# A change to a kernel

A Trainium2 kernel in Tile for eight cores. Each change is traced through the code before it is run; then its result is given, and at the end why.

## The reference

~~~python
import numpy as np
import jax
import jax.numpy as jnp
def _softmax(x, axis=-1):
    return jax.nn.softmax(x, axis=axis)
def _gelu(x):
    return jax.nn.gelu(x, approximate=True)
def _silu(x):
    return jax.nn.silu(x)
def _sigmoid(x):
    return jax.nn.sigmoid(x)
def _layernorm(x, axis=-1, eps=1e-05):
    m = jnp.mean(x, axis=axis, keepdims=True)
    v = jnp.var(x, axis=axis, keepdims=True)
    return (x - m) / jnp.sqrt(v + eps)
def _scatter_add(tgt, idx, src, axis=0):
    return tgt.at[idx].add(src)
def _segment_sum(src, seg, n):
    return jax.ops.segment_sum(src, seg, n)
kernel_name = 'mk_adaln_ffn_d1_seqx_r4_7fd389'
def setup_float32(seed: int=0):
    np.random.seed(seed)
    _w = jnp.asarray
    def _rec_inputs():
        import jax
        import jax.numpy as jnp
        _rk = jax.random.key(0)
        x = 7.22e-05 + 1 * jax.random.normal(jax.random.fold_in(_rk, 1), (16, 256, 512), jnp.float32)
        _lenS = 256 - jax.random.randint(jax.random.fold_in(_rk, 7), (16,), 0, max(1, 256 // 4) + 1, jnp.int32)
        _lenS2 = 256 - jax.random.randint(jax.random.fold_in(_rk, 8), (16,), 0, max(1, 256 // 4) + 1, jnp.int32)
        cond_2048 = jax.random.bernoulli(jax.random.fold_in(_rk, 11), 0.8975, (16, 512)).astype(jnp.float32)
        return (x, cond_2048)
    x, cond_2048 = _rec_inputs()
    def _L0_cond_setup():
        import jax, jax.numpy as jnp
        import numpy as np
        import math
        D_MODEL = 256
        NUM_HEAD = 16
        NEG_INF = -1e+30
        key = jax.random.key(0)
        k_x, k_m, k_q, k_k, k_v = jax.random.split(key, 5)
        B, C, T = (4, D_MODEL, 512)
        x = jax.random.normal(k_x, (B, C, T), dtype=jnp.float32)
        mask = (jax.random.uniform(k_m, (B, T)) < 0.9).astype(jnp.float32)
        limit = math.sqrt(6.0 / (C + C))
        Wq = jax.random.uniform(k_q, (C, C), minval=-limit, maxval=limit, dtype=jnp.float32)
        Wk = jax.random.uniform(k_k, (C, C), minval=-limit, maxval=limit, dtype=jnp.float32)
        Wv = jax.random.uniform(k_v, (C, C), minval=-limit, maxval=limit, dtype=jnp.float32)
        b = jnp.zeros((1,), dtype=jnp.float32)
        return {'x': x, 'mask': mask, 'Wq': Wq, 'Wk': Wk, 'Wv': Wv, 'b': b}
    _L0_cond_all = _L0_cond_setup()
    _L0_cond_in = {k: v for k, v in _L0_cond_all.items() if k in ('Wq', 'Wk', 'Wv', 'b')}
    del _L0_cond_all
    def _L0_ffn_setup():
        import jax, jax.numpy as jnp
        import numpy as np
        GROUP_SIZE = 64
        def ternary_quant(w_fp32, g=GROUP_SIZE):
            w = w_fp32.astype(jnp.bfloat16)
            w_g = w.reshape(-1, g)
            scale = jnp.clip(jnp.mean(jnp.abs(w_g), axis=-1, keepdims=True), 1e-08, None)
            q = jnp.clip(jnp.round(w_g / scale), -1, 1)
            w_hat = (q * scale).reshape(w.shape)
            return w + jax.lax.stop_gradient(w_hat - w)
        def rms_norm(x):
            eps = jnp.finfo(x.dtype).eps.astype(jnp.float32)
            xf = x.astype(jnp.float32)
            inv = jax.lax.rsqrt(jnp.mean(xf * xf, axis=-1, keepdims=True) + eps)
            return (xf * inv).astype(x.dtype)
        key = jax.random.key(0)
        k1, k2, k3 = jax.random.split(key, 3)
        B, S, D = (2, 512, 512)
        H = 4 * D
        x = jax.random.normal(k1, (B, S, D), dtype=jnp.float32).astype(jnp.bfloat16)
        w_gate_up = jax.random.normal(k2, (2 * H, D), dtype=jnp.float32) * 0.02
        w_proj = jax.random.normal(k3, (D, H), dtype=jnp.float32) * 0.02
        return {'x': x, 'w_gate_up': w_gate_up, 'w_proj': w_proj}
    _L0_ffn_all = _L0_ffn_setup()
    _L0_ffn_in = {k: v for k, v in _L0_ffn_all.items() if k in ('w_gate_up', 'w_proj')}
    del _L0_ffn_all
    return {'x': x, 'cond_2048': cond_2048, 'L0_cond_Wq': _L0_cond_in['Wq'], 'L0_cond_Wk': _L0_cond_in['Wk'], 'L0_cond_Wv': _L0_cond_in['Wv'], 'L0_cond_b': _L0_cond_in['b'], 'L0_ffn_w_gate_up': _L0_ffn_in['w_gate_up'], 'L0_ffn_w_proj': _L0_ffn_in['w_proj']}
def reference_float32(x, cond_2048, L0_cond_Wq, L0_cond_Wk, L0_cond_Wv, L0_cond_b, L0_ffn_w_gate_up, L0_ffn_w_proj):
    import jax
    import jax.numpy as jnp
    def _L0_cond_ref(x, mask, Wq, Wk, Wv, b):
        import jax, jax.numpy as jnp
        import numpy as np
        import math
        D_MODEL = 256
        NUM_HEAD = 16
        NEG_INF = -1e+30
        B, C, T = x.shape
        H = NUM_HEAD
        Dh = C // H
        def proj(W):
            y = jnp.einsum('oc,bct->bto', W, x)
            return y.reshape(B, T, H, Dh).transpose(0, 2, 1, 3)
        Q, K, V = (proj(Wq), proj(Wk), proj(Wv))
        att = jnp.einsum('bhqd,bhkd->bhqk', Q, K) * (1.0 / math.sqrt(Dh))
        att = att + b[0]
        m = mask[:, None, None, :]
        att = att * m + (1.0 - m) * NEG_INF
        att = jax.nn.softmax(att, axis=-1)
        y = jnp.einsum('bhqk,bhkd->bhqd', att, V)
        y = y.transpose(0, 2, 1, 3).reshape(B, T, C)
        return y.transpose(0, 2, 1)
    def _L0_ffn_ref(x, w_gate_up, w_proj):
        import jax, jax.numpy as jnp
        import numpy as np
        GROUP_SIZE = 64
        def ternary_quant(w_fp32, g=GROUP_SIZE):
            w = w_fp32.astype(jnp.bfloat16)
            w_g = w.reshape(-1, g)
            scale = jnp.clip(jnp.mean(jnp.abs(w_g), axis=-1, keepdims=True), 1e-08, None)
            q = jnp.clip(jnp.round(w_g / scale), -1, 1)
            w_hat = (q * scale).reshape(w.shape)
            return w + jax.lax.stop_gradient(w_hat - w)
        def rms_norm(x):
            eps = jnp.finfo(x.dtype).eps.astype(jnp.float32)
            xf = x.astype(jnp.float32)
            inv = jax.lax.rsqrt(jnp.mean(xf * xf, axis=-1, keepdims=True) + eps)
            return (xf * inv).astype(x.dtype)
        wq_gu = ternary_quant(w_gate_up)
        gu = jnp.einsum('bsd,hd->bsh', x, wq_gu)
        gate, up = jnp.split(gu, 2, axis=-1)
        h = jax.nn.silu(gate) * up
        hn = rms_norm(h)
        wq_p = ternary_quant(w_proj)
        return jnp.einsum('bsh,dh->bsd', hn, wq_p)
    x = x + _L0_ffn_ref(_L0_cond_ref(x, cond_2048, L0_cond_Wq, L0_cond_Wk, L0_cond_Wv, L0_cond_b), L0_ffn_w_gate_up, L0_ffn_w_proj)
    return x
_drawn_inputs = setup_float32
def setup_float32(seed=0):
    import zlib
    import numpy as np
    out = dict(_drawn_inputs(seed))
    spreads = {}
    factors = {}
    for name, (base, spread) in spreads.items():
        noise = np.random.default_rng([zlib.crc32(name.encode()), seed]).standard_normal(out[name].shape)
        drawn = base * np.exp(spread * noise) if base else spread * noise
        out[name] = jnp.asarray(drawn.astype(out[name].dtype))
    for name, factor in factors.items():
        out[name] = (out[name] * factor).astype(out[name].dtype)
    return out
def setup_inputs():
    return {k: jnp.asarray(v).astype(jnp.bfloat16) for k, v in setup_float32(0).items()}
def reference(**inputs):
    out = reference_float32(**{k: v.astype(jnp.float32) for k, v in inputs.items()})
    return jax.tree.map(lambda v: v.astype(jnp.bfloat16), out)
~~~

## The kernel

This version passes the check below.

~~~python
import concourse.tile as tile
import concourse.bass as bass
from concourse import mybir
from concourse.masks import make_identity
BF = mybir.dt.bfloat16
F32 = mybir.dt.float32
I32 = mybir.dt.int32
U16 = mybir.dt.uint16
AF = mybir.ActivationFunctionType
ALU = mybir.AluOpType
AX = mybir.AxisListType
GROUP = [list(range(8))]
EPS = 1.1920928955078125e-07
SAFE = 300.0
def input_shard_spec():
    c = ("core_a", "core_b", "hbm")
    return {
        "x": (c, None, None),
        "cond_2048": (c, None),
        "L0_ffn_w_gate_up": (c, None),
        "L0_ffn_w_proj": (None, c),
    }
def kernel(tc, ins, outs):
    nc = tc.nc
    out = outs[0]
    x, cond = ins["x"], ins["cond_2048"]
    with tc.sbuf_pool(name="cs", bufs=1) as cs, \
         tc.sbuf_pool(name="wk", bufs=2) as wk, \
         tc.psum_pool(name="ps3", bufs=1) as ps3, \
         tc.psum_pool(name="ps1", bufs=2) as ps1, \
         tc.psum_pool(name="psV", bufs=1) as psV, \
         tc.psum_pool(name="psG", bufs=2) as psG, \
         tc.manual_schedule():
        wqkv = cs.tile([128, 3, 2, 256], BF, name="wqkv")
        xt = cs.tile([128, 4, 512], BF, name="xt")
        wg = cs.tile([128, 3072], BF, name="wg")
        mr = cs.tile([2, 512], BF, name="mr")
        xr = x[:, :, :].rearrange("b (k p) t -> p b k t", p=128)
        wsrc = ins["L0_ffn_w_gate_up"][:, :].rearrange("(a p) d -> p a d", p=128)
        wdst = wg[:, 0:2048].rearrange("p (a d) -> p a d", a=4)
        nc.scalar.dma_start(out=wqkv[:, 1, 0], in_=ins["L0_cond_Wk"][0:128, :])
        nc.scalar.dma_start(out=mr[:], in_=cond[:, :])
        nc.sync.dma_start(out=wqkv[:, 0, 0], in_=ins["L0_cond_Wq"][0:128, :])
        nc.sync.dma_start(out=xt[:, 0:2], in_=xr[:, 0])
        nc.sync.dma_start(out=wdst[:, 0:2], in_=wsrc[:, 0:2])
        for i, n in enumerate(("L0_cond_Wq", "L0_cond_Wk")):
            nc.sync.dma_start(out=wqkv[:, i, 1], in_=ins[n][128:256, :])
        nc.sync.dma_start(out=wqkv[:, 2], in_=ins["L0_cond_Wv"][:, :].rearrange("(a p) c -> p a c", p=128))
        nc.sync.dma_start(out=wdst[:, 2:4], in_=wsrc[:, 2:4])
        nc.sync.dma_start(out=xt[:, 2:4], in_=xr[:, 1])
        nc.sync.dma_start(out=wg[:, 2048:3072].rearrange("p (a d) -> p a d", a=4),
                          in_=ins["L0_ffn_w_proj"][:, :].rearrange("(a p) d -> p a d", p=128))
        warm = cs.tile([128, 512], BF, name="warm")
        nc.vector.memset(warm[:], 0.0)
        one = cs.tile([128, 1], F32, name="one")
        nc.vector.memset(one[:], 1.0)
        ones_bf = cs.tile([128, 1], BF, name="ones_bf")
        nc.vector.memset(ones_bf[:], 1.0)
        mhalf = cs.tile([128, 1], F32, name="mhalf")
        nc.vector.memset(mhalf[:], -0.5)
        tdum = cs.tile([128, 1], F32, name="tdum")
        nc.scalar.activation(tdum[:], one[:], AF.Exp)
        ident = cs.tile([128, 128], BF, name="ident")
        make_identity(nc, ident[:])
        pidx = cs.tile([128, 1], I32, name="pidx")
        nc.gpsimd.iota(pidx[:], pattern=[[0, 1]], base=0, channel_multiplier=1)
        jidx = cs.tile([128, 128], I32, name="jidx")
        nc.gpsimd.iota(jidx[:], pattern=[[1, 128]], base=0, channel_multiplier=0)
        ph = cs.tile([128, 1], I32, name="ph")
        nc.vector.tensor_scalar(ph[:], pidx[:], 4, None, op0=ALU.arith_shift_right)
        par = cs.tile([128, 1], I32, name="par")
        nc.vector.tensor_scalar(par[:], ph[:], 1, None, op0=ALU.bitwise_and)
        jh = cs.tile([128, 128], I32, name="jh")
        nc.vector.tensor_scalar(jh[:], jidx[:], 4, None, op0=ALU.arith_shift_right)
        phf = cs.tile([128, 1], F32, name="phf")
        nc.vector.tensor_copy(phf[:], ph[:])
        eo = cs.tile([128, 2], F32, name="eo")
        nc.vector.tensor_scalar(eo[:, 0:1], par[:], 0, None, op0=ALU.is_equal)
        nc.vector.tensor_scalar(eo[:, 1:2], par[:], 1, None, op0=ALU.is_equal)
        bdiag = cs.tile([128, 128], F32, name="bdiag")
        nc.vector.tensor_scalar(bdiag[:], jh[:], phf[:, 0:1], None, op0=ALU.is_equal)
        b64 = cs.tile([128, 128], BF, name="b64")
        nc.vector.memset(b64[:], 0.0)
        nc.vector.memset(b64[0:64, 0:64], 1.0)
        nc.vector.memset(b64[64:128, 64:128], 1.0)
        ones2 = cs.tile([2, 128], BF, name="ones2")
        nc.vector.memset(ones2[:], 1.0)
        ones_sq = cs.tile([128, 128], BF, name="ones_sq")
        nc.gpsimd.memset(ones_sq[:], 1.0)
        gall = cs.tile([128, 4], F32, name="gall")
        qmx = cs.tile([128, 4], F32, name="qmx")
        kmx = cs.tile([128, 4], F32, name="kmx")
        idf2 = cs.tile([2, 2], F32, name="idf2")
        nc.vector.tensor_copy(idf2[:], ident[0:2, 0:2])
        wps = ps3.tile([128, 3, 512], F32, name="wps", tag="t3")
        for _ in range(7):
            nc.tensor.matmul(wps[:, 0], warm[:, 0:128], warm[:], start=True, stop=True)
        def warm_pe(n, pool, tag):
            d = pool.tile([128, 512], F32, name="warmps", tag=tag)
            for _ in range(n):
                nc.tensor.matmul(d[:], warm[:, 0:128], warm[:], start=True, stop=True)
        wT = cs.tile([128, 3, 2, 256], BF, name="wT")
        def wtrans(parts, pool, tag, copy):
            tp = pool.tile([128, len(parts), 2, 128], BF, name="tp", tag=tag)
            for n, (i, ob) in enumerate(parts):
                for cb in range(2):
                    nc.tensor.transpose(tp[:, n, cb], wqkv[:, i, ob, cb * 128:(cb + 1) * 128], ident[:])
            (i, ob), (j, ob2) = parts[0], parts[-1]
            if i == j:
                dst = wT[:, i].rearrange("p c (o f) -> p o c f", o=2)[:, ob:ob2 + 1]
            else:
                dst = wT[:, i:j + 1, :, ob * 128:(ob + 1) * 128]
            if copy is nc.scalar:
                nc.scalar.copy(dst, tp[:])
            else:
                copy.tensor_copy(dst, tp[:])
        mcol = cs.tile([128, 10], F32, name="mcol")
        eff = cs.tile([2, 512], BF, name="eff")
        gd = cs.tile([2, 2], BF, name="gd")
        ge = cs.tile([128, 2, 2], F32, name="ge")
        def mask_a():
            a0 = cs.tile([2, 512], F32, name="a0")
            mm = cs.tile([2, 1], F32, name="mm")
            am = cs.tile([2, 1], F32, name="am")
            gv = cs.tile([2, 1], F32, name="gv")
            nc.vector.tensor_reduce(out=mm[:], in_=mr[:], op=ALU.max, axis=AX.X)
            nc.vector.tensor_scalar(am[:], mm[:], -1.0, 1.0, op0=ALU.mult, op1=ALU.add)
            nc.vector.tensor_scalar(gv[:], am[:], 0.0, None, op0=ALU.is_equal)
            nc.vector.tensor_scalar(gd[:], ident[0:2, 0:2], gv[:, 0:1], None, op0=ALU.mult)
            nc.vector.tensor_scalar(a0[:], mr[:], -1.0, 1.0, op0=ALU.mult, op1=ALU.add)
            nc.vector.tensor_scalar(eff[:], a0[:], am[:, 0:1], None, op0=ALU.is_equal)
        qs, ks, vs, yT = {}, {}, {}, {}
        BV = dict(pool=psV, tag="v")
        BG = dict(pool=psG, tag="g")
        qst = {}
        def qk_mm(c, i, pool=psG, tag="g"):
            b, ob = divmod(c, 2)
            osl = slice(ob * 128, ob * 128 + 128)
            qp = pool.tile([128, 512], F32, name="qk"[i] + "p", tag=tag)
            for cb in range(2):
                nc.tensor.matmul(qp[:], wT[:, i, cb, osl], xt[:, 2 * b + cb], start=cb == 0, stop=cb == 1)
            return qp
        def rmax(out, in_):
            nc.vector.tensor_reduce(out=out, in_=in_, op=ALU.max, axis=AX.X, apply_absolute_value=True)
        def gq(c):
            return mcol[:, 8 + c // 2:9 + c // 2]
        def q_part(c, bank):
            qp = qk_mm(c, 0, **bank)
            qs[c] = cs.tile([128, 512], BF, name=f"qt{c}")
            if c > 2:
                nc.scalar.copy(qs[c][:], qp[:])
            else:
                nc.vector.tensor_copy(qs[c][:], qp[:])
        kps, krs = {}, {}
        def k_mm(c, bank):
            kps[c] = qk_mm(c, 1, **bank)
        def k_evac(c):
            kp = kps[c]
            ke = cs.tile([128, 2, 512], BF, name=f"ke{c}")
            kr = cs.tile([128, 512], BF, name=f"kr{c}")
            if c > 2:
                nc.scalar.activation(kr[:], kp[:], AF.Copy, scale=gq(c))
            else:
                nc.vector.tensor_scalar(kr[:], kp[:], gq(c), None, op0=ALU.mult)
            for p in range(2):
                nc.gpsimd.tensor_scalar(ke[:, p], kr[:], eo[:, p:p + 1], None, op0=ALU.mult)
            ks[c], krs[c] = ke, kr
        def k_part(c, bank):
            k_mm(c, bank)
            k_evac(c)
        def q_max(c):
            rmax(qmx[:, c:c + 1], qs[c][:])
        def k_max(c):
            rmax(kmx[:, c:c + 1], krs[c][:] if c else ks[c][:].rearrange("p a t -> p (a t)"))
        def qkv_first():
            mps = psV.tile([128, 8], F32, name="mps", tag="v")
            qp = qk_mm(0, 0)
            gps = ps1.tile([128, 2], F32, name="gps", tag="t1")
            nc.tensor.matmul(gps[:], ones2[:], gd[:], start=True, stop=True)
            kp = qk_mm(0, 1)
            for kb in range(4):
                nc.tensor.matmul(mps[:, 2 * kb:2 * kb + 2], eff[:, kb * 128:(kb + 1) * 128], ident[0:2, 0:2],
                                 start=True, stop=True)
            qt = cs.tile([128, 512], BF, name="qt0")
            ke = cs.tile([128, 2, 512], BF, name="ke0")
            qs[0], ks[0] = qt, ke
            nc.scalar.copy(qt[:], qp[:])
            nc.vector.tensor_tensor(ge[:], eo[:].unsqueeze(1).broadcast_to([128, 2, 2]),
                                    gps[:].unsqueeze(2).broadcast_to([128, 2, 2]), op=ALU.mult)
            for p, lo, hi in ((0, 0, 128), (0, 128, 512), (1, 0, 512)):
                nc.vector.tensor_scalar(ke[:, p, lo:hi], kp[:, lo:hi], ge[:, 0, p:p + 1], None, op0=ALU.mult)
                if lo == 0 and p == 0:
                    nc.scalar.copy(mcol[:, 0:8], mps[:])
                    nc.scalar.copy(mcol[:, 8:10], gps[:])
        fl = cs.tile([128, 16], F32, name="fl")
        fl_all = cs.tile([128, 8, 16], F32, name="fl_all")
        unsafe = cs.tile([128, 1], I32, name="unsafe")
        okc = cs.tile([128, 1], BF, name="okc")
        qk = cs.tile([128, 4], F32, name="qk")
        def flag_qk():
            nc.vector.tensor_mul(qk[:], qmx[:], kmx[:])
        def flag_rows():
            bp = psV.tile([128, 4], F32, name="bp", tag="v")
            nc.tensor.matmul(bp[:], bdiag[:], qk[:], start=True, stop=True)
            nc.vector.tensor_scalar(gall[:], bp[:], SAFE, None, op0=ALU.is_le)
            oks = cs.tile([128, 1], F32, name="oks")
            nc.vector.tensor_reduce(out=oks[:], in_=gall[:], op=ALU.add, axis=AX.X)
            nc.vector.tensor_copy(okc[:], oks[:])
        def flag():
            n = psV.tile([128, 1], F32, name="nsafe", tag="v")
            nc.tensor.matmul(n[:], ones_sq[:], okc[:], start=True, stop=True)
            nc.vector.tensor_scalar(fl[:], n[:].broadcast_to([128, 16]), 511.5, None, op0=ALU.is_lt)
            with tc.collective(replica_groups=GROUP, shared_outs=[fl_all[:]], sems=1) as cc:
                inc = cc.remote_dma_broadcast_einops(fl_all[:], fl[:], remote_sem=cc.sems[0],
                                                     repeat="R p f -> S p R f")
                cc.wait_inc(cc.sems[0], inc, acquire=[fl_all[:]])
        def flag_any():
            nc.vector.tensor_reduce(out=unsafe[:], in_=fl_all[:, :, 0], op=ALU.max, axis=AX.X)
        def vproj(b, h, pool=psG, tag="g"):
            if h == 0:
                va = cs.tile([128, 4, 16, 17], BF, name=f"va{b}")
                vs[b] = va
                nc.gpsimd.tensor_copy(va[:, :, :, 16],
                                      mcol[:, b:8:2].unsqueeze(2).broadcast_to([128, 4, 16]))
            va = vs[b]
            vp = pool.tile([128, 2, 16, 16], F32, name="vp", tag=tag)
            for j in range(2):
                tb = 2 * h + j
                for cb in range(2):
                    nc.tensor.matmul(vp[:, j].rearrange("p a d -> p (a d)"),
                                     xt[:, 2 * b + cb, tb * 128:(tb + 1) * 128], wT[:, 2, cb],
                                     start=cb == 0, stop=cb == 1)
            nc.vector.tensor_tensor(va[:, 2 * h:2 * h + 2, :, 0:16], vp[:],
                                    mcol[:, 4 * h + b:4 * h + b + 3:2].unsqueeze(2).unsqueeze(3)
                                    .broadcast_to([128, 2, 16, 16]), op=ALU.mult)
        sc, pt = {}, {}
        def scores(k):
            c, pr, kb = k // 8, (k % 8) // 4, k % 4
            t3 = ps3.tile([128, 3, 512], F32, name="t3")
            t1 = ps1.tile([128, 512], F32, name="t1")
            for i in range(4):
                r = 32 * i
                nc.tensor.matmul(t3[:, i] if i < 3 else t1[:], ks[c][r:r + 32, pr, kb * 128:(kb + 1) * 128],
                                 qs[c][r:r + 32], start=True, stop=True)
            sc[k] = (t3, t1)
        def exp_a(k):
            p = wk.tile([128, 4, 512], BF, name="p", bufs=9)
            nc.scalar.activation(p[:, 0:3], sc[k][0][:], AF.Exp, scale=0.25)
            pt[k] = p
        def exp_b(k):
            nc.scalar.activation(pt[k][:, 3], sc[k][1][:], AF.Exp, scale=0.25)
        pvt = {}
        def pv_head(c, pr, i):
            b, ob = divmod(c, 2)
            if i == 0:
                pvt[c, pr] = psV.tile([128, 4, 4, 17], F32, name="pv", tag="v")
            pv = pvt[c, pr]
            k0 = 8 * c + 4 * pr
            for qb in range(4):
                for kb in range(4):
                    nc.tensor.matmul(pv[:, qb, i], pt[k0 + kb][:, i, qb * 128:(qb + 1) * 128],
                                     vs[b][:, kb, 8 * ob + 2 * i + pr], start=kb == 0, stop=kb == 3)
            if i == 3:
                if pr == 0:
                    yT[c] = cs.tile([128, 4, 2, 64], BF, name=f"y{c}")
                y = yT[c]
                rc = wk.tile([128, 4, 4], F32, name="rc")
                nc.vector.reciprocal(rc[:], pv[:, :, :, 16])
                nc.vector.tensor_tensor(y[:, :, pr].rearrange("p q (h d) -> p q h d", d=16),
                                        pv[:, :, :, 0:16], rc[:].unsqueeze(3).broadcast_to([128, 4, 4, 16]),
                                        op=ALU.mult)
        def exact_attention(c):
            b, ob = divmod(c, 2)
            kp = qk_mm(c, 1, **BV)
            mx = wk.tile([128, 4, 512], BF, name="mx", tag="p", bufs=9)
            kx, qh, px, pxt = (mx[:, n] for n in range(4))
            nc.vector.tensor_scalar(kx, kp[:], gq(c), None, op0=ALU.mult)
            bias = wk.tile([2, 512], BF, name="bias", bufs=1)
            nc.vector.tensor_scalar(bias[:], eff[:], -1.0, 1e30, op0=ALU.add, op1=ALU.mult)
            sel = wk.tile([2, 128], BF, name="sel", bufs=1)
            nc.vector.tensor_scalar(sel[:], ones2[:], idf2[:, b:b + 1], None, op0=ALU.mult)
            yf = yT[c][:].rearrange("p q e d -> p (q e d)")
            vf = vs[b][:].rearrange("p k h d -> p k (h d)")
            with tc.For_i(0, 32, 1) as it:
                h, qb = it // 4, it % 4
                nc.vector.tensor_scalar(qh, qs[c][:], bdiag[:, bass.ds(h * 16, 1)], None, op0=ALU.mult)
                sp = psV.tile([128, 512], F32, name="sx", tag="v")
                nc.tensor.matmul(sp[:], qh[:, bass.ds(qb * 128, 128)], kx, start=True, stop=False)
                nc.tensor.matmul(sp[:], sel[:], bias[:], start=False, stop=True)
                nm = wk.tile([128, 1], F32, name="nm", bufs=1)
                nc.vector.tensor_reduce(out=nm[:], in_=sp[:], op=ALU.max, axis=AX.X)
                nc.vector.tensor_scalar(nm[:], nm[:], -0.25, None, op0=ALU.mult)
                nc.scalar.activation(px, sp[:], AF.Exp, bias=nm[:, 0:1], scale=0.25)
                tp = psV.tile([128, 512], BF, name="pxt", tag="v")
                for kb in range(4):
                    nc.tensor.transpose(tp[:, kb * 128:(kb + 1) * 128], px[:, kb * 128:(kb + 1) * 128], ident[:])
                nc.vector.tensor_copy(pxt, tp[:])
                pv = psV.tile([128, 17], F32, name="pvx", tag="v")
                for kb in range(4):
                    nc.tensor.matmul(pv[:], pxt[:, kb * 128:(kb + 1) * 128],
                                     vf[:, kb, bass.ds(h * 17 + 136 * ob, 17)], start=kb == 0, stop=kb == 3)
                rc = wk.tile([128, 1], F32, name="rcx", bufs=1)
                nc.vector.reciprocal(rc[:], pv[:, 16:17])
                nc.vector.tensor_scalar(yf[:, bass.ds(qb * 128 + (h % 2) * 64 + (h // 2) * 16, 16)], pv[:, 0:16],
                                        rc[:, 0:1], None, op0=ALU.mult)
        def exact_ffn(c):
            yc = yT[c][:].rearrange("p q e (i d) -> p q i e d", d=16)
            with tc.For_i(0, 8, 1) as t:
                for n in range(2):
                    wf = WA[n][:].rearrange("p r f -> p (r f)")
                    gu = psV.tile([128, 2, 128], F32, name="gux", tag="v")
                    for i in range(2):
                        for kb in range(4):
                            o = (t // 2) * 1024 + (t % 2) * 128 + (4096 * i + 256 * kb)
                            nc.tensor.matmul(gu[:, i], wf[:, bass.ds(o, 128)], yc[:, kb], start=kb == 0, stop=kb == 3)
                    th = wk.tile([128, 256], BF, name="tanh", bufs=3)[:, 0:128]
                    nc.scalar.activation(th, gu[:, 0], AF.Tanh)
                    sl = wk.tile([128, 256], BF, name="sl", bufs=3)[:, 0:128]
                    nc.vector.scalar_tensor_tensor(sl, th, 1.0, gu[:, 0], op0=ALU.add, op1=ALU.mult)
                    hd = hT[c][:, bass.ds(8 * n + t, 1)].rearrange("p j f -> p (j f)")
                    h2 = h2T[c][:, bass.ds(8 * n + t, 1)].rearrange("p j f -> p (j f)")
                    nc.vector.tensor_tensor(hd, sl, gu[:, 1], op=ALU.mult)
                    nc.vector.tensor_tensor(h2, hd, hd, op=ALU.mult)
        WA = [cs.tile([128, 8, 1024], BF, name=f"WA{i}") for i in range(3)]
        wst = {}
        def w_load(i, evac, pool=psG, tag="g"):
            tp = pool.tile([128, 1024], BF, name="tpw", tag=tag)
            for j in range(8):
                if i < 2:
                    src = wg[:, (2 * i + j % 2) * 512 + (j // 2) * 128:][:, 0:128]
                else:
                    src = wg[:, 2048 + (j % 4) * 256 + (j // 4) * 128:][:, 0:128]
                nc.tensor.transpose(tp[:, j * 128:(j + 1) * 128], src, ident[:])
            raw = wk.tile([128, 1024], BF, name="wraw")
            ab = wk.tile([128, 1024], BF, name="wabs")
            wst[i] = [raw, ab]
            if evac == "act":
                nc.scalar.copy(raw[:], tp[:])
            else:
                nc.vector.tensor_copy(raw[:], tp[:])
                w_abs(i)
        def w_abs(i):
            raw, ab = wst[i]
            nc.vector.tensor_scalar(ab[:].bitcast(U16), raw[:].bitcast(U16), 0x7FFF, None, op0=ALU.bitwise_and)
        def w_scale(i, j, pool=psG, tag="g"):
            raw, ab = wst[i][0:2]
            if j == 0:
                wst[i].append(wk.tile([128, 1024], BF, name="whalf"))
            half = wst[i][2]
            sp = pool.tile([128, 512], F32, name="sp", tag=tag)
            nc.tensor.matmul(sp[:], b64[:], ab[:, j * 512:(j + 1) * 512], start=True, stop=True)
            nc.vector.tensor_scalar(half[:, j * 512:(j + 1) * 512], sp[:], 1.0 / 128.0, 0.5e-8,
                                    op0=ALU.mult, op1=ALU.max)
        def w_gt(i):
            raw, ab, half = wst[i]
            nc.vector.tensor_tensor(ab[:], ab[:], half[:], op=ALU.is_gt)
        def w_sign(i):
            raw, ab, half = wst[i]
            nc.vector.tensor_scalar(raw[:].bitcast(U16), raw[:].bitcast(U16), 0x8000, None, op0=ALU.bitwise_and)
            nc.vector.tensor_tensor(raw[:].bitcast(U16), raw[:].bitcast(U16), half[:].bitcast(U16),
                                    op=ALU.bitwise_or)
        def w_send(i, eng):
            raw, ab, half = wst[i]
            mine = cs.tile([128, 1024], BF, name=f"mine{i}")
            eng.tensor_tensor(mine[:], raw[:], ab[:], op=ALU.mult)
            with tc.collective(replica_groups=GROUP, shared_outs=[WA[i][:]], sems=1) as cc:
                inc = cc.remote_dma_broadcast_einops(WA[i][:], mine[:], remote_sem=cc.sems[0],
                                                     repeat="R p f -> S p R f")
                cc.wait_inc(cc.sems[0], inc, acquire=[WA[i][:]])
        hT, h2T, gut = {}, {}, {}
        HBS = ((0, 1, 4, 5), (8, 9, 12, 13), (2, 3, 6, 7), (10, 11, 14, 15))
        def gu_mm(hc, u, tail=False, bank=None):
            c, pr = divmod(hc, 2)
            if pr == 0 and u == 0 and c not in hT:
                hT[c] = wk.tile([128, 16, 128], BF, name="h")
                h2T[c] = wk.tile([128, 16, 128], BF, name="h2")
            if bank:
                gt = bank["pool"].tile([128, 512], F32, name="gux", tag=bank["tag"])
            elif tail and u % 2:
                gt = ps1.tile([128, 512], F32, name="gu1", tag="t1")
            else:
                gt = psG.tile([128, 512], F32, name="gu", tag="g")
            gu = gt[:].rearrange("p (a f) -> p a f", a=8)
            ysl = yT[c][:, :, pr]
            for i in range(8):
                hb = HBS[u][i % 4]
                r = hb // 4 + (4 if i >= 4 else 0)
                wv = WA[(hb % 4) // 2][:, r].rearrange("p (k f) -> p k f", k=4)
                for kb in range(4):
                    nc.tensor.matmul(gu[:, i], wv[:, kb, (hb % 2) * 128:(hb % 2) * 128 + 128], ysl[:, kb],
                                     start=kb == 0, stop=kb == 3)
            gut[hc, u] = gu
        def gu_act(hc, u, last=False):
            c, pr = divmod(hc, 2)
            gu = gut[hc, u]
            th = wk.tile([128, 256], BF, name="tanh", bufs=3)[:].rearrange("p (a f) -> p a f", a=4)
            nc.scalar.activation(th, gu[:, 0:4], AF.Tanh)
            sl = wk.tile([128, 256], BF, name="sl", bufs=3)[:].rearrange("p (a f) -> p a f", a=4)
            nc.vector.scalar_tensor_tensor(sl, th, 1.0, gu[:, 0:4], op0=ALU.add, op1=ALU.mult)
            hd = hT[c][:, 4 * u:4 * u + 4].rearrange("p j (i e d) -> p j i e d", e=2, d=16)[:, :, :, pr]
            h2d = h2T[c][:, 4 * u:4 * u + 4].rearrange("p j (i e d) -> p j i e d", e=2, d=16)[:, :, :, pr]
            nc.vector.tensor_tensor(hd, sl.rearrange("p j (i d) -> p j i d", d=16),
                                    gu[:, 4:8].rearrange("p j (i d) -> p j i d", d=16), op=ALU.mult)
            (nc.vector if last else nc.gpsimd).tensor_tensor(h2d, hd, hd, op=ALU.mult)
        ppt, invt, sst = {}, {}, {}
        def sumsq(c, lo=0, hi=16, tail=False):
            if lo == 0:
                sst[c] = (ps1 if tail else psV).tile([128, 1], F32, name="ss", tag="t1" if tail else "v")
            ss = sst[c]
            for hb in range(lo, hi):
                nc.tensor.matmul(ss[:], h2T[c][:, hb], ones_bf[:], start=hb == 0, stop=hb == 15)
            if hi == 16:
                v = wk.tile([128, 1], F32, name="v")
                nc.vector.tensor_scalar(v[:], ss[:], 0.25 / 2048.0, EPS / 16.0, op0=ALU.mult, op1=ALU.add)
                if c not in invt:
                    invt[c] = cs.tile([128, 1], F32, name=f"inv{c}")
                nc.gpsimd.tensor_tensor(invt[c][:], v[:], mhalf[:], op=ALU.pow)
        def proj(c, lo, hi, d0, d1, pool=None, tag="v"):
            if lo == 0:
                ppt[c, d0] = (pool or psV).tile([128, d1 - d0], F32, name="pp", tag=tag)[:]
            for j in range(lo, hi):
                hb = HBS[j // 4][j % 4]
                o = (hb % 2) * 512
                nc.tensor.matmul(ppt[c, d0], hT[c][:, j], WA[2][:, hb // 2, o + d0:o + d1],
                                 start=j == 0, stop=j == 15)
        ot, evt = {}, {}
        def scale_res(c, d0, d1):
            if c not in ot:
                ot[c] = cs.tile([128, 512], BF, name=f"o{c}")
            nc.vector.scalar_tensor_tensor(ot[c][:, d0:d1], ppt[c, d0], invt[c][:, 0:1], xt[:, c, d0:d1],
                                           op0=ALU.mult, op1=ALU.add)
        def projq(c, q):
            proj(c, 0, 16, q * 128, q * 128 + 128)
            scale_res(c, q * 128, q * 128 + 128)
        def store(c, d0, d1):
            b, ob = divmod(c, 2)
            dst = out[:, ob * 128:(ob + 1) * 128, d0:d1].rearrange("(r b) p t -> b p r t", b=2)
            nc.sync.dma_start(out=dst[b], in_=evt[c, d0][:])
        def bcast(cc, i, c, d0, d1):
            return cc.remote_dma_broadcast_einops(evt[c, d0][:], ot[c][:, d0:d1], remote_sem=cc.sems[i],
                                                  repeat="R p f -> S p R f")
        def new_every(c, d0=0, d1=512):
            if (c, d0) not in evt:
                evt[c, d0] = cs.tile([128, 8, d1 - d0], BF, name=f"every{c}_{d0}")
            return evt[c, d0][:]
        def send(c):
            with tc.collective(replica_groups=GROUP, shared_outs=[new_every(c)], sems=1) as cc:
                inc = bcast(cc, 0, c, 0, 512)
                cc.wait_inc(cc.sems[0], inc, acquire=[evt[c, 0][:]])
            store(c, 0, 512)
        mask_a()
        wtrans([(0, 0)], psG, "g", nc.scalar)
        wtrans([(1, 0)], psG, "g", nc.scalar)
        for _ in range(1):
            nc.tensor.matmul(wps[:, 1], warm[:, 0:128], warm[:], start=True, stop=True)
        qkv_first()
        scores(0)
        exp_a(0)
        w_load(0, "dve")
        wtrans([(2, 0), (2, 1)], psV, "v", nc.scalar)
        exp_b(0)
        fill = {k: [] for k in range(64)}
        post = {k: [] for k in range(64)}
        def at(k, fn, *a, **kw):
            fill[k].append((fn, a, kw))
        at(2, warm_pe, 2, **BV)
        at(4, warm_pe, 2, **BG)
        at(0, w_scale, 0, 0)
        at(0, w_scale, 0, 1)
        at(0, w_gt, 0)
        at(0, w_sign, 0)
        at(0, w_send, 0, nc.vector)
        at(1, vproj, 0, 0, **BV)
        at(1, vproj, 0, 1)
        at(1, w_load, 1, "dve")
        at(2, wtrans, [(0, 1), (1, 1)], psV, "v", nc.vector)
        at(3, w_scale, 1, 0)
        at(3, w_scale, 1, 1)
        at(3, w_gt, 1)
        at(3, w_sign, 1)
        at(3, w_send, 1, nc.vector)
        at(5, q_part, 1, BG)
        at(5, k_mm, 1, BG)
        at(5, k_evac, 1)
        at(6, w_load, 2, "dve", **BV)
        at(7, w_scale, 2, 0, **BV)
        at(9, w_scale, 2, 1, **BV)
        at(9, w_gt, 2)
        at(10, q_part, 2, BV)
        at(10, w_sign, 2)
        at(10, w_send, 2, nc.gpsimd)
        at(11, k_part, 2, BV)
        at(13, vproj, 1, 0, **BV)
        at(15, vproj, 1, 1, **BV)
        at(14, q_part, 3, BV)
        at(19, k_part, 3, BV)
        at(25, flag_rows)
        at(27, flag)
        at(17, projq, 0, 0)
        at(22, sumsq, 1)
        bg = {k: fill[k] for k in fill}
        fill = {k: [] for k in range(64)}
        for hc in range(8):
            c, pr = divmod(hc, 2)
            at(4 * hc + 4, pv_head, c, pr, 2)
            at(4 * hc + 4, pv_head, c, pr, 3)
        for k in range(40):
            fill[k].extend(bg[k])
        late = []
        for hc in range(8):
            for u in range(4):
                k = 4 * hc + (6 if hc < 2 else 5) + u
                if k < 32:
                    at(k, gu_mm, hc, u)
                    post[k + 1].append((hc, u))
                else:
                    late.append((hc, u))
        for k, fn, c in ((16, q_max, 0), (17, q_max, 1), (18, k_max, 0), (19, k_max, 1), (20, q_max, 2), (21, k_max, 2),
                         (22, q_max, 3), (23, k_max, 3)):
            at(k, fn, c)
        at(16, sumsq, 0)
        at(17, projq, 0, 1)
        at(18, projq, 0, 2)
        at(24, flag_qk)
        at(21, projq, 0, 3)
        for c in range(3):
            for q, k in enumerate((14, 17, 18, 21)):
                if c == 1:
                    at(8 + k, projq, c, q)
        def exact_all():
            with tc.If(nc.values_load(unsafe[0:1, 0:1], min_val=0, max_val=1) == 1):
                for d in (hT, h2T):
                    hx = wk.tile([128, 4, 512], BF, name="hx", tag="p", bufs=9)
                    for c in range(4):
                        d[c] = hx[:].rearrange("p a (b t) -> p (a b) t", b=4)
                for c in range(4):
                    exact_attention(c)
                    exact_ffn(c)
                    sumsq(c)
                    proj(c, 0, 16, 0, 512)
                    scale_res(c, 0, 512)
                    if c == 3:
                        evt[c, 0] = evt[0, 0]
                    send(c)
        at(22, send, 0)
        at(32, flag_any)
        at(30, send, 1)
        at(30, sumsq, 2)
        at(30, projq, 2, 0)
        for hc in range(8):
            c, pr = divmod(hc, 2)
            at(4 * hc + 3, pv_head, c, pr, 0)
            at(4 * hc + 3, pv_head, c, pr, 1)
        for k in range(32):
            if k:
                exp_a(k)
                for cu in post[k]:
                    gu_act(*cu)
                exp_b(k)
            if k < 31:
                scores(k + 1)
            for fn, a, kw in fill[k]:
                fn(*a, **kw)
        for cu in post[32]:
            gu_act(*cu)
        for fn, a, kw in fill[32]:
            fn(*a, **kw)
        parts = ((2, 0, 512), (3, 0, 256), (3, 256, 512))
        with tc.collective(replica_groups=GROUP, shared_outs=[new_every(*p) for p in parts], sems=3) as cc:
            for q in range(1, 4):
                pool, tag = ((psG, "g"), (ps1, "t1"), (psV, "v"))[q - 1]
                proj(2, 0, 16, q * 128, q * 128 + 128, pool, tag)
                scale_res(2, q * 128, q * 128 + 128)
            inc = bcast(cc, 0, *parts[0])
            cc.wait_inc(cc.sems[0], inc, acquire=[evt[2, 0][:]])
            store(*parts[0])
            prev = None
            for j, (hc, u) in enumerate(late):
                gu_mm(hc, u, tail=True)
                if prev:
                    gu_act(*prev)
                prev = (hc, u)
            gu_act(*prev, last=True)
            proj(3, 0, 12, 0, 256)
            sumsq(3, 0, 12, tail=True)
            sumsq(3, 12, 16, tail=True)
            proj(3, 12, 16, 0, 256)
            scale_res(3, 0, 256)
            inc = bcast(cc, 1, *parts[1])
            proj(3, 0, 16, 256, 512, pool=psG, tag="g")
            scale_res(3, 256, 512)
            inc2 = bcast(cc, 2, *parts[2])
            cc.wait_inc(cc.sems[1], inc, acquire=[evt[3, 0][:]])
            store(*parts[1])
            cc.wait_inc(cc.sems[2], inc2, acquire=[evt[3, 256][:]])
            store(*parts[2])
        exact_all()
~~~

## The check

Each version is built for the chip and then run in the instruction-level simulator with its race detector on. The run must end, and the outputs must be finite and agree with the reference within bounds. A version can fail by a data race, a semaphore race, a deadlock, NaN or inf, wrong values, a read of memory that it has not written, or a refusal by the build. The simulator fills memory that was never written with NaN and refuses most reads of bytes that still belong to an earlier tile. Tile gives a tile its slot at its first write; tiles of one tag take their slots in the order in which the code first writes them, while other ready work may be reordered; a deadlock over slots is found when the kernel is built. The race detector takes semaphore waits and drains, with what follows from them, as order. Queue order serves between TensorE's matmuls and transposes, except in the row-tile case below; on another engine it does not order a compute instruction's write after an earlier compute instruction's read, whatever the distance. It also counts as data races, when nothing orders them, two engines on one PSUM bank and 32-partition quadrant, reads included; two matmuls from different row tiles of one tiling mode into one bank and quadrant; and two Pool instructions in which different Q7 cores both read or both write the same 16 partitions, the cores being counted from each operand's start partition. A wait on an engine's compute instruction covers its earlier compute instructions. Most reads of SBUF or PSUM bytes last written under another tensor's name are refused, padding included.

## Change 1, to the kernel above

~~~diff
--- before.py
+++ after.py
@@ -87,7 +87,7 @@
         nc.vector.memset(ones2[:], 1.0)
         ones_sq = cs.tile([128, 128], BF, name="ones_sq")
         nc.gpsimd.memset(ones_sq[:], 1.0)
-        gall = cs.tile([128, 4], F32, name="gall")
+        gall = cs.tile([128, 8], F32, name="gall")
         qmx = cs.tile([128, 4], F32, name="qmx")
         kmx = cs.tile([128, 4], F32, name="kmx")
         idf2 = cs.tile([2, 2], F32, name="idf2")
@@ -154,6 +154,21 @@
         kps, krs = {}, {}
         def k_mm(c, bank):
             kps[c] = qk_mm(c, 1, **bank)
+        def bound(qm, km):
+            qk = wk.tile([128, 1], F32, name="qk")
+            nc.vector.tensor_mul(qk[:], qm, km)
+            bp = psV.tile([128, 1], F32, name="bp", tag="v")
+            nc.tensor.matmul(bp[:], bdiag[:], qk[:], start=True, stop=True)
+            return bp
+        def gate(c):
+            bp = bound(qmx[:, c:c + 1], kmx[:, c:c + 1])
+            nc.vector.scalar_tensor_tensor(gall[:, 2 * c:2 * c + 2], bp[:].broadcast_to([128, 2]), SAFE, eo[:],
+                                           op0=ALU.is_le, op1=ALU.mult)
+        def k_gate(c):
+            gate(c)
+            for p in range(2):
+                (nc.gpsimd if p or c > 1 else nc.vector).tensor_scalar(
+                    ks[c][:, p], krs[c][:], gall[:, 2 * c + p:2 * c + p + 1], None, op0=ALU.mult)
         def k_evac(c):
             kp = kps[c]
             ke = cs.tile([128, 2, 512], BF, name=f"ke{c}")
@@ -162,8 +177,6 @@
                 nc.scalar.activation(kr[:], kp[:], AF.Copy, scale=gq(c))
             else:
                 nc.vector.tensor_scalar(kr[:], kp[:], gq(c), None, op0=ALU.mult)
-            for p in range(2):
-                nc.gpsimd.tensor_scalar(ke[:, p], kr[:], eo[:, p:p + 1], None, op0=ALU.mult)
             ks[c], krs[c] = ke, kr
         def k_part(c, bank):
             k_mm(c, bank)
@@ -171,7 +184,7 @@
         def q_max(c):
             rmax(qmx[:, c:c + 1], qs[c][:])
         def k_max(c):
-            rmax(kmx[:, c:c + 1], krs[c][:] if c else ks[c][:].rearrange("p a t -> p (a t)"))
+            rmax(kmx[:, c:c + 1], krs[c][:])
         def qkv_first():
             mps = psV.tile([128, 8], F32, name="mps", tag="v")
             qp = qk_mm(0, 0)
@@ -183,26 +196,34 @@
                                  start=True, stop=True)
             qt = cs.tile([128, 512], BF, name="qt0")
             ke = cs.tile([128, 2, 512], BF, name="ke0")
-            qs[0], ks[0] = qt, ke
-            nc.scalar.copy(qt[:], qp[:])
+            qs[0], ks[0], kps[0] = qt, ke, kp
+            nc.scalar.copy(mcol[:, 8:10], gps[:])
+            rmax(qmx[:, 0:1], qp[:])
             nc.vector.tensor_tensor(ge[:], eo[:].unsqueeze(1).broadcast_to([128, 2, 2]),
                                     gps[:].unsqueeze(2).broadcast_to([128, 2, 2]), op=ALU.mult)
-            for p, lo, hi in ((0, 0, 128), (0, 128, 512), (1, 0, 512)):
-                nc.vector.tensor_scalar(ke[:, p, lo:hi], kp[:, lo:hi], ge[:, 0, p:p + 1], None, op0=ALU.mult)
-                if lo == 0 and p == 0:
-                    nc.scalar.copy(mcol[:, 0:8], mps[:])
-                    nc.scalar.copy(mcol[:, 8:10], gps[:])
+            nc.scalar.copy(mcol[:, 0:8], mps[:])
+            nc.scalar.copy(qt[:], qp[:])
+            km = cs.tile([128, 2], F32, name="km")
+            g0 = cs.tile([128, 2], F32, name="g0")
+            rmax(km[:, 0:1], kp[:, 0:128])
+            bp = bound(qmx[:, 0:1], km[:, 0:1])
+            rmax(km[:, 1:2], kp[:, 128:512])
+            nc.vector.scalar_tensor_tensor(g0[:], bp[:].broadcast_to([128, 2]), SAFE, ge[:, 0],
+                                           op0=ALU.is_le, op1=ALU.mult)
+            nc.vector.tensor_scalar(ke[:, 0, 0:128], kp[:, 0:128], g0[:, 0:1], None, op0=ALU.mult)
+            nc.vector.tensor_reduce(out=kmx[:, 0:1], in_=km[:], op=ALU.max, axis=AX.X)
+        g1 = cs.tile([128, 2], F32, name="g1")
+        def gate_first():
+            gate(0)
+            nc.vector.tensor_mul(g1[:], gall[:, 0:2], ge[:, 0])
+            nc.vector.tensor_scalar(ks[0][:, 0, 128:512], kps[0][:, 128:512], g1[:, 0:1], None, op0=ALU.mult)
+        def k_odd():
+            nc.vector.tensor_scalar(ks[0][:, 1], kps[0][:], g1[:, 1:2], None, op0=ALU.mult)
         fl = cs.tile([128, 16], F32, name="fl")
         fl_all = cs.tile([128, 8, 16], F32, name="fl_all")
         unsafe = cs.tile([128, 1], I32, name="unsafe")
         okc = cs.tile([128, 1], BF, name="okc")
-        qk = cs.tile([128, 4], F32, name="qk")
-        def flag_qk():
-            nc.vector.tensor_mul(qk[:], qmx[:], kmx[:])
         def flag_rows():
-            bp = psV.tile([128, 4], F32, name="bp", tag="v")
-            nc.tensor.matmul(bp[:], bdiag[:], qk[:], start=True, stop=True)
-            nc.vector.tensor_scalar(gall[:], bp[:], SAFE, None, op0=ALU.is_le)
             oks = cs.tile([128, 1], F32, name="oks")
             nc.vector.tensor_reduce(out=oks[:], in_=gall[:], op=ALU.add, axis=AX.X)
             nc.vector.tensor_copy(okc[:], oks[:])
@@ -456,7 +477,9 @@
         qkv_first()
         scores(0)
         exp_a(0)
+        gate_first()
         w_load(0, "dve")
+        k_odd()
         wtrans([(2, 0), (2, 1)], psV, "v", nc.scalar)
         exp_b(0)
         fill = {k: [] for k in range(64)}
@@ -464,7 +487,6 @@
         def at(k, fn, *a, **kw):
             fill[k].append((fn, a, kw))
         at(2, warm_pe, 2, **BV)
-        at(4, warm_pe, 2, **BG)
         at(0, w_scale, 0, 0)
         at(0, w_scale, 0, 1)
         at(0, w_gt, 0)
@@ -479,10 +501,13 @@
         at(3, w_gt, 1)
         at(3, w_sign, 1)
         at(3, w_send, 1, nc.vector)
-        at(5, q_part, 1, BG)
-        at(5, k_mm, 1, BG)
-        at(5, k_evac, 1)
-        at(6, w_load, 2, "dve", **BV)
+        at(4, q_part, 1, BG)
+        at(4, q_max, 1)
+        at(5, k_part, 1, BG)
+        at(5, k_max, 1)
+        at(6, k_gate, 1)
+        at(14, k_gate, 2)
+        at(22, k_gate, 3)
         at(7, w_scale, 2, 0, **BV)
         at(9, w_scale, 2, 1, **BV)
         at(9, w_gt, 2)
@@ -492,9 +517,8 @@
         at(11, k_part, 2, BV)
         at(13, vproj, 1, 0, **BV)
         at(15, vproj, 1, 1, **BV)
-        at(14, q_part, 3, BV)
         at(19, k_part, 3, BV)
-        at(25, flag_rows)
+        at(24, flag_rows)
         at(27, flag)
         at(17, projq, 0, 0)
         at(22, sumsq, 1)
@@ -515,13 +539,15 @@
                     post[k + 1].append((hc, u))
                 else:
                     late.append((hc, u))
-        for k, fn, c in ((16, q_max, 0), (17, q_max, 1), (18, k_max, 0), (19, k_max, 1), (20, q_max, 2), (21, k_max, 2),
-                         (22, q_max, 3), (23, k_max, 3)):
-            at(k, fn, c)
+        at(6, w_load, 2, "dve", **BV)
+        at(11, q_max, 2)
+        at(12, k_max, 2)
+        at(14, q_part, 3, BV)
         at(16, sumsq, 0)
+        at(16, q_max, 3)
         at(17, projq, 0, 1)
         at(18, projq, 0, 2)
-        at(24, flag_qk)
+        at(20, k_max, 3)
         at(21, projq, 0, 3)
         for c in range(3):
             for q, k in enumerate((14, 17, 18, 21)):
~~~

### Trace

1. The hunks, in order.
 - `gall` grows from [128, 4] to [128, 8] F32 in `cs`.
 - New `bound`, `gate`, `k_gate`: a `wk` tile `qk` [128, 1] F32 (2 slots), a `psV` tile `bp` [128, 1] of tag "v", writes to `gall[:, 2c:2c+2]` and to `ks[c]`.
 - `k_evac` loses the two Pool products that wrote `ke`.
 - `k_max` always reads `krs[c]`.
 - `qkv_first` is rewritten: `kps[0]` is set, there are maxima from PSUM, new tiles `km` and `g0`, and only `ke[:, 0, 0:128]` is written.
 - New `g1`, `gate_first`, `k_odd`. The `cs` tile `qk` and `flag_qk` go, and `flag_rows` only sums.
 - `gate_first()` comes before `w_load(0)`, and `k_odd()` after it.
 - `warm_pe` at 4 goes; `q_part(1)` moves from 5 to 4; `q_max`, `k_max` and `k_gate` get new slots.
 - `flag_rows` moves to 24; `w_load(2)` and `q_part(3)` move to the later list.

2. Does `ks[0]` have every byte before the scores read it? `scores(0)` reads `ks[0][r:r+32, 0, 0:128]`, written by the `g0` product in `qkv_first`. `scores(1)` to `scores(3)` read columns 128:512 of half 0, written in `gate_first`, which is called before the loop. `scores(4)` is issued at k=3 and reads half 1, written by `k_odd`, also before the loop. This closes for c=0.

3. For c=1, does the lost write in `k_evac` leave `ke1` unwritten? `fill[4]` runs `pv_head` 2 and 3, then `q_part(1)`, then `q_max(1)`. `fill[5]` runs `k_part(1)` and `k_max(1)`. `fill[6]` runs `k_gate(1)`, which writes both halves of `ks[1]`. `scores(8)` is issued at k=7, before `fill[7]` but after `fill[6]`. The weights `wT` for ob 1 come from `wtrans` at 2. Closed.

4. For c=2, background lists run before the later `at` calls of the same k. `q_part(2)` is at 10 and `k_part(2)` at 11 (background), `q_max(2)` at 11 (later list), `k_max(2)` at 12, `k_gate(2)` at 14, and `scores(16)` at k=15. For c=3: `q_part(3)` 14, `q_max(3)` 16, `k_part(3)` 19, `k_max(3)` 20, `k_gate(3)` 22, `scores(24)` at k=23. Each maximum is written before its `gate`. `k_max(0)`, which would miss `krs[0]`, is no longer called; `kmx[:, 0:1]` is written in `qkv_first`.

5. Can tag "v", with one slot, lock up? In `qkv_first` the first tile is `mps`. Its last read, `nc.scalar.copy(mcol[:, 0:8], mps[:])`, is written before the first `bound`. ACT runs the copy of `mcol[:, 8:10]`, that copy, then the copy to `qt`; none waits on `bp`. The first `bp` is read by the `g0` instruction before `gate_first` makes the second, and the second is read by `gate` before `wtrans` on "v". Closed.

6. Inside the loop, `pv` holds "v" from the end of `fill[4hc+3]` to the start of `fill[4hc+4]`, where heads 2 and 3 run first. `k_gate` stands at 6, 14 and 22, none of them between. At k=6 the order is `bp`, then `w_load(2)` on "v" with its copy; at 7 `w_scale(2, 0)` is done before `pv_head(0, 1, 0)` opens. At 14 it is `bp`, then `q_part(3)`, evacuated on ACT at once. At 22 `bp`, `sumsq(1)` and the `projq` calls each finish before the next. No cycle.

7. `kp` of c=0 now lives longer in `psG`, which has two slots. `qp` takes one and `kp` the other. `w_load(0)` needs the slot of `qp`, whose reads (`rmax`, the ACT copy) are written earlier. The next user is `w_scale(0, 0)`, after `k_odd`, the last read of `kp`. Had `k_odd` stood after `w_scale`, the tag would still have turned through the `w_load` slot; as written no wait points forward.

8. PSUM bank conflicts: DVE and ACT both read `qp`, and both read `gps`. These accesses are tracked per bank within a tile and serialized across engines, and the matmuls into `bp` use another bank. The Trainium skill's PSUM page counts reads against reads as a collision, and that serialization is what answers it. Closed.

9. Operand rules. `scalar_tensor_tensor` takes `bp[:].broadcast_to([128, 2])` from PSUM and `eo[:]` or `ge[:, 0]` from SBUF: one PSUM tensor input, which that page allows. Everything starts at partition 0, so no quadrant mismatch arises. Pool's operands in `k_gate` are `krs`, `gall` and `ks`, all SBUF. The fp32 matmul of `bdiag` with `qk` [128, 1] writes 4 bytes per partition of one bank. Outputs of the reductions are F32.

10. Ordering of `ks[c]` halves: for c=1 VectorE writes half 0 and Pool half 1, disjoint bytes. The Pool pointer scalars come from DVE writes of `gall`, a dependency across engines that gets a semaphore. All Pool operands start at partition 0, so each Q7 core keeps its own partitions. `k_gate(3)` precedes `send(0)` within `fill[22]`, and `k_gate(2)` at 14 follows `w_send(2)` at 10, whose wait depends on no later work of any core.

11. Values. `eo` has exactly one 1 per row, so a safe row puts 1 in one of two columns: four pairs give a sum of 4. `okc` is 4 on all 128 rows, the matmul with `ones_sq` gives 512, and 511.5 still separates; one failed chunk row lowers it by at least 1. All eight columns are written by `gate(0)`, `gate(1)`, `gate(2)`, `gate(3)` before `flag_rows` at 24.

12. Is the gated K right? For c>0, `krs` already carries `gq(c)`, and `gall` carries eo times ok. For c=0, `g1` is `gall[:, 0:2] * ge[:, 0]`, and `ge` carries eo times the batch flag. `g0` uses the maxima over the first 128 keys only, which bounds exactly the columns it scales. If a head is unsafe, K becomes 0 and the exponentials become 1, finite; the flag then sends the work to `exact_all`, which recomputes K from `wT` and keeps `qs` as written. For the drawn inputs q and k have unit spread, maxima near 3.2 over 512 tokens, so sums are near 170, under 300.

13. Space. Adding up `cs` with 32-byte padding gives 141504 bytes before the change (WA 49152, the `every` tiles 32768, ke 8192, and the rest). `wk` gives 70144 (p 36864, h and h2 16384, weight stages 12288, others). The total is 211648 against about 212,800. The change adds `km`, `g0`, `g1` (96) and two `wk` slots (64), and drops one `cs` tile (32); `gall` stays within its 32 bytes. The new total is 211776, about 1,000 bytes under. PSUM stays at 3+2+1+2 = 8 banks.

14. The other moves: `w_load(2)` still precedes `w_scale(2, 0)` at 7, and its stage buffers come free after `w_send(0)`. `flag` at 27 follows `flag_rows`. The removed `warm_pe` leaves no reader.

15. Nothing found survives. The riskiest new access is the late read of `kps[0]` in `k_odd` from a `psG` slot; it closes because `k_odd()` stands before the first `w_scale` and `w_load(0)` takes the slot of `qp`. Next is the narrow SBUF margin, which holds by about 1,000 bytes. The forecast is a pass.

Verdict before the run: it passes the check (chance of passing: 88 in 100).

### Result

The version passed the check.

## Why change 1 passed

A near version produced NaN or inf:

~~~text
concourse.bass_interp.WorkerFailure: Worker process crashed during simulation: 1 (exit code 1), 2 (exit code 1), 3 (exit code 1), 4 (exit code 1), 5 (exit code 1), 6 (exit code 1), 7 (exit code 1), 8 (exit code 1)
Worker 1 raised bass_rust.NonfiniteError: dt.float32@t3_236_set:[[1536, 128], [1, 1536]]_acted has 94002 nonfinite elements, 47.8118896484375%
(The other workers' errors are in this exception's `raised`, and on stderr.)
~~~

From that version to this one (the hunks that bear on the fault; 6 others are left out):

~~~diff
--- before.py
+++ after.py
@@ -12,5 +12,5 @@
 GROUP = [list(range(8))]
 EPS = 1.1920928955078125e-07
-SAFE = -1.0
+SAFE = 300.0
 def input_shard_spec():
     c = ("core_a", "core_b", "hbm")
@@ -155,4 +155,19 @@
         def k_mm(c, bank):
             kps[c] = qk_mm(c, 1, **bank)
+        def bound(qm, km):
+            qk = wk.tile([128, 1], F32, name="qk")
+            nc.vector.tensor_mul(qk[:], qm, km)
+            bp = psV.tile([128, 1], F32, name="bp", tag="v")
+            nc.tensor.matmul(bp[:], bdiag[:], qk[:], start=True, stop=True)
+            return bp
+        def gate(c):
+            bp = bound(qmx[:, c:c + 1], kmx[:, c:c + 1])
+            nc.vector.scalar_tensor_tensor(gall[:, 2 * c:2 * c + 2], bp[:].broadcast_to([128, 2]), SAFE, eo[:],
+                                           op0=ALU.is_le, op1=ALU.mult)
+        def k_gate(c):
+            gate(c)
+            for p in range(2):
+                (nc.gpsimd if p or c > 1 else nc.vector).tensor_scalar(
+                    ks[c][:, p], krs[c][:], gall[:, 2 * c + p:2 * c + p + 1], None, op0=ALU.mult)
         def k_evac(c):
             kp = kps[c]
@@ -163,6 +178,4 @@
             else:
                 nc.vector.tensor_scalar(kr[:], kp[:], gq(c), None, op0=ALU.mult)
-            for p in range(2):
-                nc.gpsimd.tensor_scalar(ke[:, p], kr[:], eo[:, p:p + 1], None, op0=ALU.mult)
             ks[c], krs[c] = ke, kr
         def k_part(c, bank):
@@ -184,24 +197,32 @@
             qt = cs.tile([128, 512], BF, name="qt0")
             ke = cs.tile([128, 2, 512], BF, name="ke0")
-            qs[0], ks[0] = qt, ke
-            nc.scalar.copy(qt[:], qp[:])
+            qs[0], ks[0], kps[0] = qt, ke, kp
+            nc.scalar.copy(mcol[:, 8:10], gps[:])
+            rmax(qmx[:, 0:1], qp[:])
             nc.vector.tensor_tensor(ge[:], eo[:].unsqueeze(1).broadcast_to([128, 2, 2]),
                                     gps[:].unsqueeze(2).broadcast_to([128, 2, 2]), op=ALU.mult)
-            for p, lo, hi in ((0, 0, 128), (0, 128, 512), (1, 0, 512)):
-                nc.vector.tensor_scalar(ke[:, p, lo:hi], kp[:, lo:hi], ge[:, 0, p:p + 1], None, op0=ALU.mult)
-                if lo == 0 and p == 0:
-                    nc.scalar.copy(mcol[:, 0:8], mps[:])
-                    nc.scalar.copy(mcol[:, 8:10], gps[:])
+            nc.scalar.copy(mcol[:, 0:8], mps[:])
+            nc.scalar.copy(qt[:], qp[:])
+            km = cs.tile([128, 2], F32, name="km")
+            g0 = cs.tile([128, 2], F32, name="g0")
+            rmax(km[:, 0:1], kp[:, 0:128])
+            bp = bound(qmx[:, 0:1], km[:, 0:1])
+            rmax(km[:, 1:2], kp[:, 128:512])
+            nc.vector.scalar_tensor_tensor(g0[:], bp[:].broadcast_to([128, 2]), SAFE, ge[:, 0],
+                                           op0=ALU.is_le, op1=ALU.mult)
+            nc.vector.tensor_scalar(ke[:, 0, 0:128], kp[:, 0:128], g0[:, 0:1], None, op0=ALU.mult)
+            nc.vector.tensor_reduce(out=kmx[:, 0:1], in_=km[:], op=ALU.max, axis=AX.X)
+        g1 = cs.tile([128, 2], F32, name="g1")
+        def gate_first():
+            gate(0)
+            nc.vector.tensor_mul(g1[:], gall[:, 0:2], ge[:, 0])
+            nc.vector.tensor_scalar(ks[0][:, 0, 128:512], kps[0][:, 128:512], g1[:, 0:1], None, op0=ALU.mult)
+        def k_odd():
+            nc.vector.tensor_scalar(ks[0][:, 1], kps[0][:], g1[:, 1:2], None, op0=ALU.mult)
         fl = cs.tile([128, 16], F32, name="fl")
         fl_all = cs.tile([128, 8, 16], F32, name="fl_all")
         unsafe = cs.tile([128, 1], I32, name="unsafe")
         okc = cs.tile([128, 1], BF, name="okc")
-        qk = cs.tile([128, 4], F32, name="qk")
-        def flag_qk():
-            nc.vector.tensor_mul(qk[:], qmx[:], kmx[:])
         def flag_rows():
-            bp = psV.tile([128, 4], F32, name="bp", tag="v")
-            nc.tensor.matmul(bp[:], bdiag[:], qk[:], start=True, stop=True)
-            nc.vector.tensor_scalar(gall[:], bp[:], SAFE, None, op0=ALU.is_le)
             oks = cs.tile([128, 1], F32, name="oks")
             nc.vector.tensor_reduce(out=oks[:], in_=gall[:], op=ALU.add, axis=AX.X)
@@ -246,8 +267,8 @@
         def exp_a(k):
             p = wk.tile([128, 4, 512], BF, name="p", bufs=9)
-            nc.scalar.activation(p[:, 0:3], sc[k][0][:], AF.Exp, scale=400.0)
+            nc.scalar.activation(p[:, 0:3], sc[k][0][:], AF.Exp, scale=0.25)
             pt[k] = p
         def exp_b(k):
-            nc.scalar.activation(pt[k][:, 3], sc[k][1][:], AF.Exp, scale=400.0)
+            nc.scalar.activation(pt[k][:, 3], sc[k][1][:], AF.Exp, scale=0.25)
         pvt = {}
         def pv_head(c, pr, i):
@@ -457,5 +478,7 @@
         scores(0)
         exp_a(0)
+        gate_first()
         w_load(0, "dve")
+        k_odd()
         wtrans([(2, 0), (2, 1)], psV, "v", nc.scalar)
         exp_b(0)
~~~

The easiest place to break is the softmax without a maximum: `exp_a` and `exp_b` exponentiate raw scores, and `exact_all` runs only after that pass.

The near version has no gate on K and `scale=400.0`. fp32 Exp overflows once a score passes about 88.7/400 = 0.22, which nearly half of roughly symmetric scores do. The message fits: 94002 of 196608 elements of a `t3` tile, 47.8%. Its `SAFE = -1.0` would only raise the flag for `exact_all`. The simulator stops at the first nonfinite activation, so a later recomputation cannot rescue the run.

Here two things hold. The scale is 0.25, and `bdiag` sums max|q|·max|k| over a head's 16 rows, which bounds every score up to rounding. At most `SAFE = 300.0` means an exponent of at most 75, finite even summed over 512 keys. Above that, `op0=ALU.is_le, op1=ALU.mult` puts 0 into `gall` or `g0`, K becomes 0 and Exp gives 1. Each part of `ks` that a `scores` call reads is written through such a gate before that call. On the drawn inputs the estimated bound is near 170, so the gates should pass K unchanged. The zeroing arm, and the near version's scale with the gates added, were not run. The rule comes from the code and the message.

On a chip. No chip run of this version is shown, and a pass in the simulator leaves that open.

The trace in hindsight. The forecast was right. Step 12 decided it: an unsafe head gives "K becomes 0 and the exponentials become 1, finite", and the safe sums stay under 300. It did not carry 300 on to the exponent of 75. Steps 2 to 4 close the companion risk, that a half of `ks` is read before its gated write.

Step 6 has one false count: "the `projq` calls" at 22. `fill[22]` holds a single one, `projq(1, 0)`; its conclusion about tag "v" stands.

Step 13 recounts exactly: 141504 + 70144 = 211648, then 211776, leaving about 1,000 bytes. The pass settles the build's space doubt and the slot order of tags "v" and "g". The remark in step 7 on a later `k_odd` was not run.

To carry over. When a softmax skips the maximum and relies on a flag read afterwards, check that the fast path itself stays finite: multiply the safety bound by the exponent scale, and confirm that one operand of every score matmul, here K, is gated before its first use.
